# A change to a kernel

A Trainium2 kernel in raw Bass. Each change is traced through the code before it is run; then its result is given, and at the end why.

## The inputs

From the reference program:

~~~python
kernel_name = 'mk_seq_preln_d1_jaxref_r8_e315f4'
~~~

The reference program's inputs, by name, type and shape:

~~~text
L0_attn_x: float32 [1, 2048, 128]
L0_attn_W_in: float32 [576, 128]
L0_attn_dw_weight: float32 [256, 4]
L0_attn_dw_bias: float32 [256]
L0_attn_W_bc: float32 [4096, 256]
L0_attn_W_out: float32 [128, 256]
L0_attn_skip: float32 [256]
L0_attn_A_log: float32 [32, 32]
L0_attn_dt_bias: float32 [32]
L0_ffn_W1: float32 [512, 128]
L0_ffn_b1: float32 [512]
L0_ffn_W2: float32 [128, 512]
L0_ffn_b2: float32 [128]
L0_ffn_scale: float32 []
~~~

## The kernel

This version passes the check below. Parts that the changes do not touch are left out, as marked.

~~~python
from contextlib import ExitStack
import numpy as np
import concourse.bass as bass
from concourse import mybir
F32 = mybir.dt.float32
BF16 = mybir.dt.bfloat16
ALU = mybir.AluOpType
ACT = mybir.ActivationFunctionType
P = 128
T = 2048
DM = 128
DI = 256
# ... lines 13 to 16 left out
FF = 512
L = 32
M = L // 2
TB = 256
NB = T // TB
CH = TB // L
G = NH // 4
# ... lines 24 to 35 left out
def mixer_kernel(nc, a):
    with ExitStack() as ctx:
        def sb(name, shape, dt=F32):
            return ctx.enter_context(nc.sbuf_tensor(name, shape, dt))
        def sem(name):
            return ctx.enter_context(nc.semaphore(name))
# ... lines 42 to 53 left out
        ident = sb("ident", [P, P])
# ... lines 55 to 66 left out
        x1_flat = xn_flat[:, 0:T]
        x1 = x1_flat.rearrange("p (i d) -> p i d", d=DM)
# ... lines 69 to 128 left out
        w2 = wv[:, 2048 + FF:2048 + 2 * FF].rearrange("p (b o) -> p b o", b=4)
        b2b = wv[:, 3072:3200]
# ... lines 131 to 133 left out
        xn2T = bt.rearrange("p l a -> p (l a)")
        lt = (coef, w_conv[:, :, :].rearrange("p k i -> p (k i)"))
        ps = ctx.enter_context(nc.psum_tensor("ps", [P, 8, 512], F32))
# ... lines 137 to 184 left out
        ec = sem("ec")
# ... lines 186 to 201 left out
        x1_ready = sem("x1_ready")
        ffn_w = sem("ffn_w")
# ... lines 204 to 209 left out
        norm_dve = sem("norm_dve")
# ... lines 211 to 219 left out
        o_mm = sem("o_mm")
        o_step = sem("o_step")
        o_last = sem("o_last")
        x1b = sem("x1b")
        stored = sem("stored")
        REC = 2 * 2 * M
        EH = 14
        EC = 2 * EH
# ... lines 228 to 232 left out
        UA = NB - 2
        UE = NB - 5
# ... lines 235 to 237 left out
        PRO_PAR = PRO_EXP + 14
        PRO_SPLIT = PRO_PAR + 8
        PRO_ACT = 1 + 4 + 4 + 4
        def two_ways(tile, after, before, r):
            which, at = after
            v = tile[:, which, :, at, r] if len(tile.shape) == 5 else tile[:, which, at, r]
            w = tile[:, before[0], :, before[1], r] if len(tile.shape) == 5 else tile[:, before[0], before[1], r]
# ... lines 245 to 251 stand in the diff
            return ps[:, 4 if u < UE else 2 + u % 2, 0:TB]
        block = ctx.enter_context(nc.Block())
        head = [(w_in, a["w_in"]), (ident, a["ident"]), (coef, a["sel"]), (a_ch, a["A_ch"]), (conv_b, a["conv_b"]), (skip, a["skip"])]
        rest = [(band, a["band"]), (causal, a["causal"]), (w_out, a["w_out"])]
        NHEAD = len(head) + 6
        NREST = len(rest)
        @block.sync
        def _(sp):
            sp.dma_start(xin, a["x"].rearrange("(i p) d -> p i d", p=P)).then_inc(x_loaded, 16)
            for dst, src in head:
                full = dst[:, :] if len(dst.shape) == 2 else dst[:, :, :]
                sp.dma_start(full, src).then_inc(head_loaded, 16)
            sp.dma_start(dt_bias[:, :], a["dt_bias"].partition_broadcast(P)).then_inc(head_loaded, 16)
            sp.dma_start(w_conv[:, :, :].rearrange("p k i -> p (k i)"),
                         a["conv_w"].partition_broadcast(P)).then_inc(head_loaded, 16)
            for r in range(0, P, NH):
                sp.dma_start(a_exp[r:r + 32, :], a["A_log"]).then_inc(head_loaded, 16)
            for dst, src in rest:
                full = dst[:, :] if len(dst.shape) == 2 else dst[:, :, :]
                sp.dma_start(full, src).then_inc(w_loaded, 16)
            xtiles = a["x"].rearrange("(b i p) d -> b p i d", i=2, p=P)
            def weights(b, gh):
                for q in (2, 3, 0, 1):
                    if not isinstance(b, int) or b or gh:
                        sp.wait_ge(w_mm, 16 * b + 8 * gh - 8 + LAST_USE[q])
                    sp.dma_start(w_ring[:, q, :], a["w_bc"][4 * gh + q]).then_inc(w_slot[q], 16)
            weights(0, 0)
            x4_blocks, x4b_blocks = (a[n].rearrange("p (b t) -> b p t", t=TB) for n in ("x4", "x4b"))
            sp.wait_ge(pro_act, PRO_ACT - 3)
            sp.dma_start(x4[:, :], xT4[:, 0:TB]).then_inc(x4_ready, 16)
            sp.wait_ge(pro_act, PRO_ACT)
            sp.dma_start(a["x4"], xT4).then_inc(x4_stored, 16)
            sp.wait_ge(pro, PRO_SPLIT - 4)
            for k in range(3):
                sp.dma_start(x4b[NH * k:NH * k + NH, :], xsplit[k][0:NH, 0:TB]).then_inc(x4b_ready, 16)
            sp.wait_ge(pro, PRO_SPLIT)
            for k in range(3):
                sp.dma_start(a["x4b"][NH * k:NH * k + NH, :], xsplit[k][0:NH, :]).then_inc(x4_stored, 16)
            def residual_rows(b):
                sp.wait_ge(x1_ready, b + 1)
                sp.dma_start(xt[:, :, :], xtiles[b]).then_inc(xt_loaded, 16)
            def steps_of(b):
                sp.wait_ge(d_mm, 2 * b)
                sp.dma_start(x4[:, :], x4_blocks[b]).then_inc(x4_ready, 16)
                sp.wait_ge(x4_stored, 64)
                sp.wait_ge(dtv_mm, b)
                sp.dma_start(x4b[:, :], x4b_blocks[b]).then_inc(x4b_ready, 16)
            sp.wait_ge(x4_stored, 64)
# ... lines 300 to 309 left out
            sp.wait_ge(w_mm, 16 * NB - 8 + max(LAST_USE[2:]))
            sp.dma_start(w1, a["w1"]).then_inc(ffn_w, 16)
            sp.dma_start(w2, a["w2"]).then_inc(ffn_w, 16)
            sp.dma_start(b2b, a["b2"].partition_broadcast(P)).then_inc(ffn_w, 16)
            sp.dma_start(b1, a["b1"]).then_inc(ffn_w, 16)
            sp.dma_start(scale, a["scale"].partition_broadcast(P)).then_inc(ffn_w, 16)
            sp.wait_ge(d_mm, 2 * NB)
            sp.wait_ge(val_mm, NB)
            sp.wait_ge(norm_act, 1)
            for i in range(2):
                sp.dma_start(lt[i][0:1, :].rearrange("o (t d) -> o t d", d=DM),
                             xn2[1 + 8 * i:9 + 8 * i, 0, 0, :]).then_inc(lt_moved, 16)
# ... lines 322 to 331 stand in the diff
        def _(pe):
            def value(b, bank=7):
                pe.wait_ge(raw_ready, 16 * b)
                for half in range(2):
                    for tap in range(KC):
                        mm = pe.matmul(ps[:, bank, TB * half:TB * half + TB], w_conv[:, tap, P * half:P * half + P],
# ... lines 338 to 340 left out
            def gate(b):
                pe.wait_ge(raw_ready, 16 * b + 16)
                for half in range(2):
                    col = DI + P * half
                    mm = pe.matmul(ps[:, 6, TB * half:TB * half + TB], w_in[:, col:col + P],
                                   xn_flat[:, HALO:][:, bass.ds(b * (HALO + TB), TB)], start=True, stop=True)
                mm.then_inc(gate_mm, 1)
            def d_rows(b, gh, bank=6):
# ... lines 349 to 353 left out
                elif bank == 6:
                    pe.wait_ge(d_out, 2 * b + 1)
                for g4 in range(4):
                    g = 4 * gh + g4
                    mm = pe.matmul(ps[:, bank + g4 // 2, TB * (g4 % 2):TB * (g4 % 2) + TB],
                                   coef[:, P * g:P * g + P], x4[:, :], start=True, stop=True)
                mm.then_inc(d_mm, 1)
            def dt_rows(b):
                pe.wait_ge(x4b_ready, 16 * b + 48)
                pe.wait_ge(ec, EC * b)
# ... lines 364 to 369 left out
            def dt_inner(b):
                pe.wait_ge(coef_used, 10 * b + 10)
                for half in range(2):
                    mm = pe.matmul(ps[:, 3, TB * half:TB * half + TB], sel_in[:, P * half:P * half + P], x4b[:, :],
                                   start=True, stop=True)
                mm.then_inc(dtv_mm, 1)
            def product(b, gh, u):
# ... lines 377 to 386 left out
                for i in range(2):
                    g4 = 2 * pair + i
                    for half in range(2):
                        mm = pe.matmul(ps[:, 6 + u % 2, TB * i:TB * i + TB], weights[:, half, P * g4:P * g4 + P],
                                       V[:, half, :], start=(half == 0), stop=(half == 1))
                mm.then_inc(w_mm, 1)
            def sums(b, gh, m):
                if m == 0:
                    if gh == 0:
                        pe.wait_ge(x1_ready, b)
# ... lines 397 to 399 left out
                for i in range(2):
                    for u in (2 * m, 2 * m + 1):
                        q, pair = UNITS[u]
                        col = 28 - 16 * (q // 2) - 8 * pair - 4 * i
                        mm = pe.matmul(ps[32 * (q % 2):32 * (q % 2) + 32, 4, 0:TB], band[:, col:col + 32],
# ... lines 405 to 407 left out
            def scale(b, k):
# ... lines 409 to 414 left out
                elif k == 1:
                    pe.wait_ge(ub_ready, 4 * b + 4)
                    pe.wait_ge(dtv_used, b + 1)
                else:
                    pe.wait_ge(ec, EC * b + FREE[k])
# ... lines 420 to 424 left out
            def own_values(b):
                pe.wait_ge(vt_ready, b + 1)
                for gh in range(2):
                    for r in range(4):
                        for j in range(4):
                            g4 = (j + r) % 4
                            col = CH * DH * (4 * gh + g4)
                            mm = pe.matmul(ps[32 * j:32 * j + 32, 2, col:col + CH * DH],
                                           ident[:, 32 * g4:32 * g4 + 32], VT[:, gh, :, DH * j:DH * j + DH],
                                           start=True, stop=True)
                mm.then_inc(ub_mm, 1)
            def chunk_inputs(b, gh):
                pe.wait_ge(et_ready, 4 * b + 2 * gh + 2)
                pe.wait_ge(ub_ready, 4 * b + 4)
                if gh == 0:
                    pe.wait_ge(x1_ready, b + 1)
                else:
                    pe.wait_ge(gm_ready, 3 * b + 2)
                for c in range(CH):
                    for comp in range(2):
                        for g4 in range(4):
                            gc = (4 * gh + g4) * CH + c
                            col = 4 * DH * (2 * c + comp)
                            mm = pe.matmul(ps[32 * g4:32 * g4 + 32, 5, col:col + 4 * DH], ET[:, comp, gc, :],
                                           ub[:, gc, :], start=True, stop=True)
                mm.then_inc(k_mm, 1)
            def inputs_moved(b, gh):
                pe.wait_ge(kraw_ready, 2 * b + gh + 1)
                by_group = ps[:, 5, :].rearrange("p (a g d) -> p a g d", g=4, d=DH)
                for r in range(4):
                    for j in range(4):
                        g4 = (j + r) % 4
                        mm = pe.matmul(by_group[32 * j:32 * j + 32, :, g4, :], ident[:, 32 * g4:32 * g4 + 32],
                                       kraw[:, :, DH * j:DH * j + DH], start=True, stop=True)
                mm.then_inc(kin_mm, 1)
            def scores(b, gh, part):
                if part == 0:
                    pe.wait_ge(ec, EC * b + EH * gh + EH)
                    pe.wait_ge(ec_pool, EP * b + 4 * gh + 4)
                    pe.wait_ge(kin_ready, 2 * b + gh + 1)
                    if gh == 1 and b + 1 < NB:
                        pe.wait_ge(coef_used, 10 * b + 20)
                elif part == 2 and gh == 0:
                    pe.wait_ge(gm_ready, 3 * b + 1)
                pe.sem_inc(begun, 1)
                for k in range(8 * part, 8 * part + 8):
                    gc, bank = HG * gh + k, 5 if gh == 0 else k // 16
                    for comp in range(2):
                        for j in range(4):
                            rows = slice(32 * j, 32 * j + 32)
                            mm = pe.matmul(ps[rows, bank, L * (k % 16):L * (k % 16) + L], EF[comp][rows, gc, :],
                                           C_rows[rows, comp, gc // CH, gc % CH, :], start=(comp == 0), stop=(comp == 1))
                if part == 3 or (part == 1 and (gh == 0 or b + 1 == NB)):
                    mm.then_inc(g_mm, 1)
            def out_rows(g, c):
                return ps[32 * (g % 4):32 * (g % 4) + 32, 5, (g // 4) * TB + c * L:(g // 4) * TB + c * L + L]
            def outputs_local(b, halves=(0, 1)):
                if 0 in halves:
                    pe.wait_ge(sv_ready, 2 * b + 2)
                    pe.wait_ge(gm_ready, 3 * b + 2)
                    for half in range(2):
                        pe.matmul(ps[:, 5, TB * half:TB * half + TB], ident[:, :], SV[:, half, :], start=(half == 0), stop=False)
                if 1 in halves:
                    pe.wait_ge(gm_ready, 3 * b + (3 if b + 1 < NB else 4))
                for c in range(CH):
                    for gh in halves:
                        for g in range(4 * gh, 4 * gh + 4):
                            gc = g * CH + c
                            mm = pe.matmul(out_rows(g, c), ub[:, gc, :], GM[gh][:, gc % HG, :], start=False, stop=False)
                if 1 in halves:
                    mm.then_inc(local_mm, 1)
            def outputs_state(b, first):
                pe.wait_ge(vb_ready, 8 * b + first + 5)
                for c in range(first, first + 4):
                    for g in range(G):
                        pe.matmul(out_rows(g, c), vb[:, c % 4, 0, g, :], C_rows[:, 0, g, c, :], start=False, stop=False)
                        mm = pe.matmul(out_rows(g, c), vb[:, c % 4, 1, g, :], C_rows[:, 1, g, c, :], start=False,
                                       stop=(c == CH - 1 and g >= 4))
                    mm.then_inc(y_mm, 1)
            def projection(b):
                pe.wait_ge(root, 2 * b + 4 if not isinstance(b, int) or b + 1 < NB else 2 * NB)
                pe.wait_ge(yg_step, 2 * b + 2)
                if b + 1 == NB:
                    pe.wait_ge(o_step, UE)
                for i in range(2):
                    for half in range(2):
                        mm = pe.matmul(ps[:, 4, DM * i:DM * i + DM], YG[:, half, P * i:P * i + P], w_out[:, half, :],
                                       start=(half == 0), stop=(half == 1))
                mm.then_inc(out_mm, 1)
            def outer_products():
                def token(t):
                    i = (t - 1) % 8
                    return lt[(t - 1) // 8][0:1, DM * i:DM * i + DM]
                pe.wait_ge(lt_moved, 32)
                pe.wait_ge(raw_ready, 16 * NB)
                for r in range(4):
                    pe.matmul(ps[:, 7, DM * r:DM * r + DM], token(2 + 2 * r), token(1 + 2 * r), start=True, stop=True)
                pe.wait_ge(gate_ready, NB)
                for r in range(4):
                    out = ps[:, 6, :].rearrange("p (q o) -> p q o", q=4)[:, :, 32 * r:32 * r + 32]
                    mm = pe.matmul(out, token(10 + 2 * r), token(9 + 2 * r).rearrange("o (k q) -> o q k", q=4),
                                   start=True, stop=True)
# ... lines 527 to 533 stand in the diff
                else:
                    pe.wait_ge(norm_dve, 2 * (u - UA) + 2)
# ... lines 536 to 574 stand in the diff
                product(b, 1, 1)
                if before:
                    chunk_inputs(b - 1, 1)
                product(b, 1, 2)
                sums(b, 1, 0)
                if before:
                    inputs_moved(b - 1, 1)
                dt_inner(b)
                if before:
                    scores(b - 1, 1, 0)
                product(b, 1, 3)
                if before:
                    scores(b - 1, 1, 1)
                product(b, 1, 4)
                sums(b, 1, 1)
                if before:
                    scores(b - 1, 1, 2)
                product(b, 1, 5)
                if before:
                    scores(b - 1, 1, 3)
                product(b, 1, 6)
                sums(b, 1, 2)
                if before:
                    outputs_local(b - 1)
                    outputs_state(b - 1, 0)
                product(b, 1, 7)
                own_values(b)
                if before:
                    outputs_state(b - 1, 4)
# ... lines 604 to 606 left out
            def second_half(b, before, after):
# ... lines 608 to 610 left out
                if before:
                    projection(b - 1)
# ... lines 613 to 621 left out
                chunk_inputs(b, 0)
                scale(b, 5)
                inputs_moved(b, 0)
                scores(b, 0, 0)
                scores(b, 0, 1)
# ... lines 627 to 629 left out
                scores(b, 0, 2)
                scale(b, 7)
                product(b + 1, 0, 3)
                scores(b, 0, 3)
# ... lines 634 to 639 left out
                product(b + 1, 0, 7)
                sums(b + 1, 0, 3)
            def last_half(b):
                outer_products()
                scale(b, 2)
                turn_tokens(0)
                turn_tokens(1)
# ... lines 647 to 696 stand in the diff
                pe.wait_ge(pro, PRO_XN + i)
                pe.transpose(psf[:, DM * i:DM * i + DM], xin[:, i, :], ident[:, :]).then_inc(pro_pe, 1)
            for i in range(TT):
                pe.wait_ge(pro_act, 1 + i // 4 + 1)
                mm = pe.matmul(psf[:, 2048 + 64 * i:2048 + 64 * i + 64],
                               xn_pad[:, i // 2, HALO + P * (i % 2):HALO + P * (i % 2) + P],
                               w_in[:, 2 * DI:], start=True, stop=True)
            mm.then_inc(pro_pe, 1)
            pe.wait_ge(pro, PRO_PAR)
            for i in range(TT):
                mm = pe.transpose(psf[:, P * i:P * i + P], par[:, i].rearrange("p k h -> p (k h)"), ident[:, :])
# ... lines 708 to 729 left out
        def _(act):
            def d_copy(b, gh, bank=6):
# ... lines 732 to 734 left out
                act.activation(d_rows_of[:, HG * gh:HG * gh + HG, 1:].rearrange("p (g c) l -> p g l c", c=CH),
                               over_time(psf[:, 512 * bank:512 * bank + 1024]), ACT.Copy).then_inc(d_out, 1)
# ... lines 737 to 739 left out
            def products_turned(b):
                act.wait_ge(pd_ready, b + 1)
                if not isinstance(b, int) or b:
                    act.wait_ge(ec, EC * b - EH + 2)
                act.activation(pd[:, :, :], d_rows_of.rearrange("p a l -> p l a"), ACT.Copy).then_inc(pd_turned, 1)
# ... lines 745 to 747 left out
            def inverse_products(b):
                act.wait_ge(ln_ready, b + 1)
                if not isinstance(b, int) or b:
                    act.wait_ge(ec, EC * b - EH + 11)
# ... lines 752 to 754 left out
            def value(b, bank=7):
# ... lines 756 to 759 left out
                for half in range(2):
                    act.activation(V[:, half, :], ps[:, bank, TB * half:TB * half + TB], ACT.Silu,
                                   bias=conv_b[:, half:half + 1]).then_inc(v_ready, 1)
            def gate(b):
                act.wait_ge(gate_mm, b + 1)
                act.wait_ge(yg_step, 2 * b)
                act.activation(by_chunk_rows(GS[:, :, :].rearrange("p h t -> p (h t)")), over_time(ps[:, 6, :]),
                               ACT.Silu).then_inc(gate_ready, 1)
            def skipped(b):
# ... lines 769 to 771 left out
                for half in range(2):
                    act.activation(SV[:, half, :].rearrange("p (c l) -> p l c", l=L),
                                   V[:, half, :].rearrange("p (l c) -> p l c", c=CH), ACT.Copy,
                                   scale=skip[:, half:half + 1]).then_inc(sv_ready, 1)
            def square(b, gh, u):
# ... lines 777 to 779 left out
                elif u == 0 and (not isinstance(b, int) or b or gh):
                    act.wait_ge(nrm_mm, 8 * b + 4 * gh)
                act.activation(sq[:, u % 3, :], ps[:, 6 + u % 2, :], ACT.Square).then_inc(sq_ready, 1)
            def copy_out(b, gh, u):
                q, pair = UNITS[u]
                if not isinstance(b, int) or b:
                    if u == 0:
                        act.wait_ge(ec_pool, EP * b - EP + 4 * gh + 4)
                    elif u == 4:
                        act.wait_ge(g_mm, 3 * b - 1 + gh)
                act.activation(raw[:, q, gh, 512 * pair:512 * pair + 512], ps[:, 6 + u % 2, :],
                               ACT.Copy).then_inc(raw_ready, 1)
# ... lines 792 to 795 left out
            def roots(b, part):
# ... lines 797 to 799 left out
                act.activation(rt[0:64, :], ps[0:64, 4, 0:TB], ACT.Sqrt).then_inc(root, 1)
                act.wait_ge(root, 2 * b + part + 1)
                act.activation(rt[0:64, :], rt[0:64, :], ACT.Identity, bias=guard[0:64, :]).then_inc(rt_step, 1)
            def split_scales(b, part):
                if not isinstance(b, int) or b:
                    act.wait_ge(r_mm, 8 * b + 4 * part - 4)
                for i, src in enumerate((rt_hi, rt_mid)):
                    act.wait_ge(split, 10 * b + 5 * part + 1 + 2 * i)
                    for k in range(2):
                        act.activation(rt3[NH * i:NH * i + NH, part, k, :], src[NH * k:NH * k + NH, :],
                                       ACT.Copy).then_inc(rt3_ready, 1)
            def own_values(b):
# ... lines 812 to 814 left out
                for j in range(4):
                    rows = slice(32 * j, 32 * j + 32)
                    act.activation(ub[rows, :, DH * j:DH * j + DH], ps[rows, 2, :].rearrange("p (a d) -> p a d", d=DH),
                                   ACT.Copy).then_inc(ub_ready, 1)
            def chunk_inputs(b, gh):
                act.wait_ge(k_mm, 2 * b + gh + 1)
                act.wait_ge(kin_mm, 2 * b + gh)
                if b >= 2:
                    act.wait_ge(ln_var, 2 * b - 2)
                act.activation(kraw[:, :, :], ps[:, 5, :].rearrange("p (a m) -> p a m", m=4 * DH),
                               ACT.Copy).then_inc(kraw_ready, 1)
            def inputs_moved(b, gh):
                act.wait_ge(kin_mm, 2 * b + gh + 1)
                act.wait_ge(st_ready, 18 * b + 1)
                act.activation(kin[:, :, :, 4 * gh:4 * gh + 4, :].rearrange("p c k g d -> p c k (g d)"),
                               ps[:, 5, :].rearrange("p (c k m) -> p c k m", c=CH, k=2), ACT.Copy).then_inc(kin_ready, 1)
            def spread_states(b, c):
                act.wait_ge(st_ready, 18 * b + 2 * c + 9)
                if c or not isinstance(b, int) or b:
                    act.wait_ge(y_mm, 8 * b + c)
                for j in range(4):
                    rows = slice(32 * j, 32 * j + 32)
                    act.activation(vb[rows, :, :, :, DH * j:DH * j + DH].rearrange("p c k g d -> p (c k g) d"),
                                   hist[rows, c:c + 4].rearrange("p c k g d -> p (c k g) d"),
                                   ACT.Copy).then_inc(vb_ready, 1)
            def token_stats(u):
                act.wait_ge(x1_ready, u + 2)
                for i in range(2):
                    t = 2 * u + i
                    act.activation(kraw[:, 4 * i:4 * i + 4, :].rearrange("p a m -> p (a m)"), x1[:, t, :], ACT.Identity,
                                   scale=-1.0 / DM, accum_out=ln_mv[:, t, 0:1]).then_inc(ln_sum, 1)
                for i in range(2):
                    t = 2 * u + i
                    act.wait_ge(ln_sum, t + 1)
                    act.activation(kraw[:, 8 + 4 * i:12 + 4 * i, :].rearrange("p a m -> p (a m)"), x1[:, t, :], ACT.Square,
                                   bias=ln_mv[:, t, 0:1], accum_out=ln_mv[:, t, 1:2]).then_inc(ln_var, 1)
            def token_roots():
                act.wait_ge(ln_var, 2 * UA)
                act.activation(ln_rstd[:, 0:2 * UA], ln_mv[:, 0:2 * UA, 1], ACT.Sqrt, bias=ln_guard[:, :],
                               scale=1.0 / DM).then_inc(root2, 1)
            def normed(u, i0=0):
                act.wait_ge(rstd_ready, 1)
                if u == 0:
                    act.wait_ge(w_mm, 16 * NB - 8 + max(LAST_USE[2:]))
                elif u >= 3:
                    act.wait_ge(lt_moved, 32)
                    act.wait_ge(turned2, u - 2)
                for i in range(i0, 2 if u or i0 else 1):
                    t = 2 * u + i
                    act.activation(xn2[:, u % 3, i, :], x1[:, t, :], ACT.Identity, bias=ln_off[:, t:t + 1],
                                   scale=ln_rstd[:, t:t + 1]).then_inc(norm_act, 1)
            def tokens_turned(u):
# ... lines 867 to 874 stand in the diff
                    act.activation(hT[:, u % 2, hb, :], hidden_rows(u, hb), ACT.Gelu,
# ... lines 876 to 882 stand in the diff
                    chunk_inputs(b - 1, 1)
                rows_out(b, 1, 2, 3)
                if before:
                    inputs_moved(b - 1, 1)
                rows_out(b, 1, 3, 4)
                if before:
                    spread_states(b - 1, 0)
# ... lines 890 to 892 left out
                if b + 1 == NB:
                    token_roots()
                    normed(0)
                if before:
                    spread_states(b - 1, 4)
# ... lines 898 to 904 left out
            def second_half(b):
# ... lines 906 to 912 left out
                chunk_inputs(b, 0)
                inputs_moved(b, 0)
# ... lines 915 to 917 left out
            def last_half(b):
                skipped(b)
                gate(b)
                normed(0, 1)
                normed(1)
                tokens_turned(0)
                tokens_turned(1)
                split_scales(b, 1)
                gelu(0)
# ... lines 927 to 955 stand in the diff
                rows_out(b, 0, 2, 3)
                logarithms(b)
                rows_out(b, 0, 3, 4)
                inverse_products(b)
                rows_out(b, 0, 4, 8)
                roots(b, 0)
            act.wait_ge(pro, 2 * TT + 1)
            act.activation(ln_rstd[:, :], ln_mv[:, :, 1], ACT.Sqrt).then_inc(pro_act, 1)
            for k in range(4):
                act.wait_ge(pro_pe, 4 * k + 4)
                act.activation(xn_pad[:, 2 * k:2 * k + 2, HALO:].rearrange("p b (l c) -> p b l c", c=CH),
                               by_chunk_rows(ps[:, k, :]), ACT.Copy).then_inc(pro_act, 1)
# ... lines 968 to 974 left out
            for k in range(4):
                act.activation(xT4[:, 512 * k:512 * k + 512], ps[:, k, :], ACT.Copy).then_inc(pro_act, 1)
# ... lines 977 to 994 left out
        def _(pool):
            def sheared(b, gh):
                ec_of, own = EC * b + EH * gh, EP * b + 4 * gh
                pool.wait_ge(ec, ec_of + 6)
                pool.tensor_tensor(by_chunk_rows(raw[:, 0, gh]), over_time(T0), over_time(E[:, 1, gh]),
                                   ALU.subtract).then_inc(ec_pool, 1)
                pool.wait_ge(ec, ec_of + 7)
                pool.tensor_tensor(by_chunk_rows(raw[:, 1, gh]), over_time(E[:, 0, gh]), over_time(T1),
                                   ALU.subtract).then_inc(ec_pool, 1)
            def added(b, gh):
                ec_of = EC * b + EH * gh
                pool.wait_ge(y_mm, 8 * b)
                for comp, part in enumerate((T0, T1)):
                    pool.wait_ge(ec, ec_of + 13 + comp)
                    pool.tensor_tensor(by_chunk_rows(C[:, comp, gh]), over_time(part), over_time(raw[:, 3 - comp, gh]),
                                       ALU.add).then_inc(ec_pool, 1)
            def split_scales(b, part):
# ... lines 1012 to 1016 left out
                pool.tensor_tensor(rt_hi[0:64, :], own, one[0:64, 0:1].broadcast_to([64, TB]), ALU.mult).then_inc(split, 1)
# ... lines 1018 to 1020 left out
                pool.tensor_tensor(rt_mid[0:64, :], own, one[0:64, 0:1].broadcast_to([64, TB]), ALU.mult).then_inc(split, 1)
# ... lines 1022 to 1029 left out
            def states(b):
                pool.wait_ge(st_ready, 18 * b + 1)
                pool.wait_ge(psi_ready, 10 * b + 10)
                for i in range(2):
                    m = across[:, i, :, :, 0].unsqueeze(3).broadcast_to([P, 2, G, DH])
                    pool.tensor_tensor(part[:, i], carry[:, :], m, ALU.mult).then_inc(st_step, 1)
                for i, src in enumerate((part[:, 0], part[:, 1])):
                    pool.wait_ge(st_step, 26 * b + 1 + i)
                    pool.tensor_tensor(st[0][:, i], src[:, 0], src[:, 1], ALU.add).then_inc(st_ready, 1)
                pool.wait_ge(kin_ready, 2 * b + 2)
                for c in range(CH):
                    pool.wait_ge(st_ready, 18 * b + 2 * c + 3)
                    pool.tensor_tensor(st_t[:, :], st[c][:, :], kin[:, c], ALU.add).then_inc(st_step, 1)
                    pool.wait_ge(st_step, 26 * b + 3 * c + 3)
                    for i, dst in enumerate((st_z, st_s)):
                        step = across[:, i, :, :, c + 1] if c + 1 < CH else to_end[:, i, :, :, CH]
                        m = step.unsqueeze(3).broadcast_to([P, 2, G, DH])
                        pool.tensor_tensor(dst[:, :], st_t[:, :], m, ALU.mult).then_inc(st_step, 1)
                    for i, src in enumerate((st_z, st_s)):
                        pool.wait_ge(st_step, 26 * b + 3 * c + 4 + i)
                        pool.tensor_tensor(st[c + 1][:, i], src[:, 0], src[:, 1], ALU.add).then_inc(st_ready, 1)
            def links(b):
# ... lines 1052 to 1054 left out
                last = pi[:, L].rearrange("p (g c) -> p g c", c=CH).unsqueeze(1).broadcast_to([P, 2, G, CH])
                by_chunk = "p k (g c) -> p k g c"
                w_end, s_end, w_0, s_0 = (q[:, :, at].rearrange(by_chunk, c=CH) for at in (L, 0) for q in (Z, S))
                pool.tensor_tensor(to_end[:, 0, :, :, 1:], w_end, last, ALU.mult).then_inc(psi_ready, 1)
# ... lines 1059 to 1077 left out
            pool.tensor_tensor(w_conv[:, :, :], w_conv[:, :, :], w_in[:, 0:DI].unsqueeze(1).broadcast_to([P, KC, DI]), ALU.mult).then_inc(zeroed, 1)
# ... lines 1079 to 1109 left out
        def _(dve):
# ... lines 1111 to 1142 left out
            def recursion(b, between):
                dve.wait_ge(coef_used, 10 * b + 10)
                for k in range(M):
                    if k in between:
                        between[k](b)
                    on, back = M + k, M - 1 - k
# ... lines 1149 to 1165 left out
            def turn_values(b):
                dve.wait_ge(v_ready, 2 * b + 2)
                dve.wait_ge(dtv_mm, b + 1)
                dve.tensor_tensor(by_chunk_rows(VD), over_time(V[:, :, :].rearrange("p a b -> p (a b)")),
                                  over_time(ps[:, 3, :]), ALU.mult).then_inc(dtv_used, 1)
# ... lines 1171 to 1189 left out
            def operands(b, gh, after_e=lambda: None, after_t=lambda: None, after_scale=lambda: None):
                n, r = EC * b + EH * gh, 8 * b + 4 * gh
                A, B = over_time(slot(0)), over_time(slot(1))
                def step(out, x, y):
                    dve.tensor_tensor(out, x, y, ALU.mult).then_inc(ec, 1)
                dve.wait_ge(r_mm, r + 1)
                step(slot(0), raw[:, 0, gh], slot(0))
                dve.wait_ge(ec, n + 1)
                step(A, A, steps(pd, gh, 0))
                dve.wait_ge(ec, n + 2)
# ... lines 1200 to 1209 left out
                dve.wait_ge(ec, n + 5)
# ... lines 1211 to 1217 left out
                dve.wait_ge(ec, n + 8)
# ... lines 1219 to 1221 left out
                dve.wait_ge(ec, n + 10)
# ... lines 1223 to 1225 left out
                dve.wait_ge(ec, n + 11)
# ... lines 1227 to 1233 left out
            def mask_scores(b, part):
                dve.wait_ge(g_mm, 3 * b + part + 1)
                if part < 2:
                    gm, scored = GM[0][:, 16 * part:16 * part + 16], ps[:, 5, :]
                elif b + 1 < NB:
                    gm, scored = GM[1], slot(0)
                else:
                    gm, scored = GM[1][:, 16 * (part - 2):16 * (part - 2) + 16], ps[:, part - 2, :]
                dve.tensor_tensor(gm, scored.rearrange("p (a l) -> p a l", l=L),
                                  causal[:, :].unsqueeze(1).broadcast_to([P, gm.shape[1], L]), ALU.mult).then_inc(gm_ready, 1)
            def gated(b):
                dve.wait_ge(y_mm, 8 * b + 8)
                dve.wait_ge(out_mm, b)
                dve.wait_ge(gate_ready, b + 1)
                dve.tensor_tensor(YG[:, :, :].rearrange("p h t -> p (h t)"), ps[:, 5, :],
                                  GS[:, :, :].rearrange("p h t -> p (h t)"), ALU.mult).then_inc(yg_step, 2)
            def residual(b):
                dve.wait_ge(out_mm, b + 1)
                dve.wait_ge(xt_loaded, 16 * b + 16)
                dve.tensor_tensor(x1_flat[:, bass.ts(b, TB)], ps[:, 4, 0:TB], xt[:, :, :].rearrange("p i d -> p (i d)"),
                                  ALU.add).then_inc(x1_ready, 1)
            def token_scales():
                m = slice(0, 2 * UA)
# ... lines 1257 to 1259 left out
                dve.wait_ge(ln_sum, 2 * UA)
                dve.tensor_tensor(ln_off[:, m], ln_mv[:, m, 0], ln_rstd[:, m], ALU.mult).then_inc(rstd_ready, 1)
            def mixed_weights():
                dve.wait_ge(outer, 1)
                dve.wait_ge(ffn_w, 80)
                dve.scalar_tensor_tensor(out=w1, in0=ps[:, 7, :], scalar=scale, in1=w1, op0=ALU.mult,
                                         op1=ALU.add).then_inc(ffn_ready, 1)
                dve.scalar_tensor_tensor(out=w2, in0=ps[:, 6, :].rearrange("p (b o) -> p b o", b=4), scalar=scale,
                                         in1=w2, op0=ALU.mult, op1=ALU.add).then_inc(ffn_ready, 1)
            def unit_stats(u):
                n = 6 * (u - UA)
                dve.wait_ge(x1_ready, u + 2)
                for i in range(2):
                    dve.bn_stats(tok_stats[:, i, :], x1[:, 2 * u + i, :]).then_inc(ln2, 1)
# ... lines 1274 to 1278 left out
                dve.tensor_scalar(v, v, LN_EPS, None, ALU.add).then_inc(ln2, 1)
            def unit_normed(u):
                m = slice(2 * u, 2 * u + 2)
                dve.wait_ge(root2, u - UA + 2)
                dve.reciprocal(ln_rstd[:, m], ln_rstd[:, m]).then_inc(ln2, 1)
                dve.wait_ge(ln2, 6 * (u - UA) + 6)
                dve.wait_ge(turned2, u - 2)
                for i in range(2):
                    t = 2 * u + i
                    dve.tensor_scalar(xn2[:, u % 3, i, :], x1[:, t, :], ln_mv[:, t, 0:1], ln_rstd[:, t:t + 1],
                                      ALU.subtract, ALU.mult).then_inc(norm_dve, 1)
# ... lines 1290 to 1310 stand in the diff
                ins.then_inc(pro, 1)
                dve.wait_ge(pro, count[0])
            dve.wait_ge(x_loaded, 16)
            for i in range(TT):
                dve.bn_stats(ln_stats[:, i, :], xin[:, i, :]).then_inc(pro, 1)
            for i in range(TT):
                dve.wait_ge(pro, i + 1)
# ... lines 1318 to 1320 left out
            link(dve.tensor_scalar(ln_mv[:, :, 1], ln_mv[:, :, 1], LN_EPS, None, ALU.add))
# ... lines 1322 to 1335 left out
            link(dve.tensor_tensor(coef[rows, :].rearrange("p (h n) -> p h n", n=NS),
                                   coef[rows, :].rearrange("p (h n) -> p h n", n=NS),
                                   a_exp[rows, :].unsqueeze(1).broadcast_to([32, NH, NS]), ALU.mult))
            dve.wait_ge(pro_pe, TT + 1)
            pp = psf[:, 2048:3072].rearrange("p (i k h) -> p i k h", k=2, h=NH)
            dtb = dt_bias[:, :].unsqueeze(1).broadcast_to([P, TT, NH])
            link(dve.tensor_tensor(tmpf[:, 2], pp[:, :, 0], dtb, ALU.add))
# ... lines 1343 to 1349 left out
            link(dve.tensor_scalar(t2, v, 2.0, None, ALU.add))
# ... lines 1351 to 1355 left out
            for c, factor in ((2.0 / 5, t2), (2.0 / 3, t2), (2.0, v)):
                link(dve.scalar_tensor_tensor(out=t3, in0=t3, scalar=c, in1=factor, op0=ALU.add, op1=ALU.mult))
# ... lines 1358 to 1361 left out
            link(dve.tensor_scalar(cc, w, 1.0, None, ALU.add))
# ... lines 1363 to 1372 left out
            dve.sem_inc(x1_ready, 1)
            def block_steps(b, before, after):
                def after_e(gh):
                    if gh == 0 and before:
                        residual(b - 1)
                    elif gh == 1:
                        if after:
                            running_products(b + 1)
                            mask_scores(b, 0)
                def after_t(gh):
# ... lines 1383 to 1386 left out
                    elif not after:
                        mask_scores(b, 0)
                hooks = {2: lambda b: row_scales(b, 0), 5: turn_values} if before else {11: lambda b: row_scales(b, 0), 12: lambda b: split_first(), 13: turn_values}
                if before:
                    hooks[8] = lambda b: mask_scores(b - 1, 2)
                    hooks[15] = lambda b: gated(b - 1)
# ... lines 1393 to 1400 left out
                operands(b, 1, after_e=lambda: after_e(1), after_t=lambda: after_t(1), after_scale=lambda: mask_scores(b, 1))
                turn_b(b, 1)
            dve.wait_ge(w_loaded, 16 * NREST)
            running_products(0)
            block_steps(0, False, True)
            for b in range(1, NB - 1):
                block_steps(b, True, True)
# ... lines 1408 to 1433 stand in the diff
           "w1": (DM, FF), "w2": (P, 4, DM), "b1": (P, 4), "b2": (DM,), "scale": (1,),
           "sel": (P, NH * NS), "band": (P, 60), "ident": (P, P), "causal": (P, L)}
def kernel(**inputs):
    import numpy as _np
    import concourse.bacc as _bacc
    from concourse.bass_utils import run_bass_kernel_spmd as _run
# ... lines 1440 to 1447 left out
    arrays = {
        "x": f["L0_attn_x"].reshape(T, DM), "w_in": win, "w_bc": wbc,
        "w_out": f["L0_attn_W_out"].T.reshape(2, P, DM).swapaxes(0, 1),
# ... lines 1451 to 1453 left out
        "w1": f["L0_ffn_W1"].T, "w2": f["L0_ffn_W2"].T.reshape(4, P, DM).swapaxes(0, 1),
# ... lines 1455 to 1457 left out
        "ident": _np.eye(P, dtype=_np.float32),
# ... lines 1459 to 1469 left out
    args["y"] = nc.dram_tensor("out_y", (T, DM), F32, kind="ExternalOutput").ap()
    mixer_kernel(nc, args)
    r = _run(nc, [feed], core_ids=[0])
    return r.results[0]["out_y"].reshape(1, T, DM)
~~~

## The check

Each version is built for the chip and then run in the instruction-level simulator with its race detector on. The run must end, and the outputs must be finite and agree with the reference within bounds. A version can fail by a data race, a semaphore race, a deadlock, NaN or inf, wrong values, a read of memory that it has not written, or a refusal by the build. The simulator fills memory that was never written with NaN and refuses most reads of bytes that still belong to an earlier tile.

## Change 1, to the kernel above

~~~diff
--- before.py
+++ after.py
@@ -245,7 +245,7 @@
             dims = [list(d) for d in v.ap]
             return bass.AP(v.tensor, v.offset, [dims[0], [w.offset - v.offset, 2]] + dims[1:])
         def turned(u):
-            return ps[:, 4, TB * u:TB * u + TB] if u < 2 else ps[:, 6, 0:TB]
+            return ps[:, 4, TB * (u % 2):TB * (u % 2) + TB] if u < 2 or u + 1 == NB else ps[:, 6, 0:TB]
         def hidden_rows(u, hb):
             return ps[:, (0 if u + 1 == NB else 6) + hb // 2, TB * (hb % 2):TB * (hb % 2) + TB]
         def results(u):
@@ -322,10 +322,7 @@
             residual_rows(NB - 1)
             yd = a["y"].rearrange("(i p) d -> p i d", p=P)
             for u in range(NB):
-                if u < UE:
-                    sp.wait_ge(o_step, u + 1)
-                else:
-                    sp.wait_ge(o_last, u - UE + 1)
+                sp.wait_ge(o_last, u + 1)
                 sp.dma_start(yd[:, 2 * u:2 * u + 2, :], x1[:, 2 * u:2 * u + 2, :]).then_inc(stored, 16)
             sp.wait_ge(stored, 16 * NB)
         @block.tensor
@@ -527,7 +524,7 @@
                 mm.then_inc(outer, 1)
             def turn_tokens(u):
                 pe.wait_ge(x1_ready, NB if u + 1 < NB else NB + 1)
-                if u >= 2:
+                if 2 <= u < NB - 1:
                     pe.wait_ge(h_ready, 4 * u - 2)
                 if u < UA:
                     pe.wait_ge(norm_act, 2 * u + 2)
@@ -536,39 +533,29 @@
                 for i in range(2):
                     mm = pe.transpose(turned(u)[:, DM * i:DM * i + DM], xn2[:, u % 3, i, :], ident[:, :])
                 mm.then_inc(turned2, 1)
-            def hidden(u):
+            def hidden(u, parts=(0, 1)):
                 pe.wait_ge(copied2, u + 1)
                 if u == 0:
                     pe.wait_ge(ffn_ready, 2)
-                for hb in range(4):
+                for hb in range(2 * parts[0], 2 * parts[-1] + 2):
                     if 0 < u < NB - 1:
                         pe.wait_ge(h_ready, 4 * u - 2 + 2 * (hb // 2))
                     pe.matmul(hidden_rows(u, hb), w1[:, P * hb:P * hb + P],
                               xn2T[:, TB * u:TB * u + TB], start=True, stop=True).then_inc(h_mm, 1)
-            def residual_added(u):
+            def back(u):
                 if u == 0:
-                    pe.wait_ge(ffn_w, 80)
                     pe.wait_ge(copied2, 2)
                 elif u < UE:
                     pe.wait_ge(o_step, u)
+                elif u < UE + 2:
+                    pe.wait_ge(ec, EC * NB)
                 else:
-                    pe.wait_ge(x1_ready, NB + 1)
-                    pe.wait_ge(o_last, u - UE - 1)
-                out = results(u)
-                pe.matmul(out, ident[:, :], x1_flat[:, TB * u:TB * u + TB], start=True, stop=False)
-                pe.matmul(out.rearrange("p (i d) -> p i d", d=DM), ident[:, :],
-                          b2b.unsqueeze(1).broadcast_to([P, 2, DM]), start=False, stop=False)
-            def back(u):
-                alone = UE <= u < NB - 1
-                if alone and u < UE + 2:
-                    pe.wait_ge(ec, EC * NB)
-                elif alone:
-                    pe.wait_ge(o_last, u - UE - 1)
+                    pe.wait_ge(o_last, u - 1)
                 for hb in range(4):
                     pe.wait_ge(h_ready, 4 * u + hb + 1)
                     for i in range(2):
                         mm = pe.matmul(results(u)[:, DM * i:DM * i + DM], hT[:, u % 2, hb, P * i:P * i + P],
-                                       w2[:, hb, :], start=(alone and hb == 0 and i == 0), stop=(hb == 3 and i == 1))
+                                       w2[:, hb, :], start=(hb == 0 and i == 0), stop=(hb == 3 and i == 1))
                 mm.then_inc(o_mm, 1)
             def first_half(b, before):
                 product(b, 1, 0)
@@ -647,50 +634,47 @@
                 scale(b, 3)
                 hidden(0)
                 scale(b, 4)
-                residual_added(0)
                 back(0)
                 chunk_inputs(b, 0)
-                hidden(1)
+                hidden(1, (0,))
+                inputs_moved(b, 0)
                 scale(b, 5)
-                inputs_moved(b, 0)
                 scores(b, 0, 0)
                 scores(b, 0, 1)
                 scale(b, 6)
+                hidden(1, (1,))
                 scale(b, 7)
                 scores(b, 0, 2)
                 scores(b, 0, 3)
-                residual_added(1)
                 back(1)
                 turn_tokens(2)
                 hidden(2)
-                residual_added(2)
-                back(2)
                 chunk_inputs(b, 1)
                 turn_tokens(3)
+                inputs_moved(b, 1)
+                back(2)
+                scores(b, 1, 0)
                 hidden(3)
-                inputs_moved(b, 1)
+                scores(b, 1, 1)
                 back(3)
-                scores(b, 1, 0)
                 turn_tokens(4)
-                scores(b, 1, 1)
+                outputs_local(b, (0,))
+                outputs_state(b, 0)
+                scores(b, 1, 2)
                 hidden(4)
-                outputs_local(b, (0,))
-                scores(b, 1, 2)
+                scores(b, 1, 3)
                 back(4)
+                outputs_local(b, (1,))
+                outputs_state(b, 4)
                 turn_tokens(5)
-                scores(b, 1, 3)
-                outputs_state(b, 0)
+                projection(b)
                 hidden(5)
-                outputs_local(b, (1,))
                 turn_tokens(6)
                 back(5)
-                outputs_state(b, 4)
                 hidden(6)
-                projection(b)
-                back(6)
-                residual_added(NB - 1)
                 turn_tokens(NB - 1)
                 hidden(NB - 1)
+                back(6)
                 back(NB - 1)
             pe.wait_ge(head_loaded, 16 * NHEAD)
             for i in range(TT):
@@ -867,8 +851,8 @@
                 act.wait_ge(turned2, max(u + 1, 2))
                 act.wait_ge(rec_a, REC * NB)
                 act.activation(xn2T[:, TB * u:TB * u + TB], turned(u), ACT.Copy).then_inc(copied2, 1)
-            def gelu(u):
-                for hb in range(4):
+            def gelu(u, parts=(0, 1)):
+                for hb in range(2 * parts[0], 2 * parts[-1] + 2):
                     act.wait_ge(h_mm, 4 * u + 2 * (hb // 2) + 2)
                     if u >= 2:
                         act.wait_ge(o_mm, u - 1)
@@ -876,7 +860,7 @@
                                    bias=b1[:, hb:hb + 1]).then_inc(h_ready, 1)
             def tokens_out(u):
                 act.wait_ge(o_mm, u + 1)
-                act.activation(x1_flat[:, TB * u:TB * u + TB], results(u), ACT.Copy).then_inc(o_step, 1)
+                act.activation(xn2T[:, TB * u:TB * u + TB], results(u), ACT.Copy).then_inc(o_step, 1)
             def first_half(b, before):
                 rows_out(b, 1, 0, 2)
                 if before:
@@ -927,29 +911,30 @@
                 normed(2)
                 tokens_out(0)
                 chunk_inputs(b, 0)
-                gelu(1)
+                gelu(1, (0,))
                 inputs_moved(b, 0)
+                gelu(1, (1,))
                 normed(3)
                 tokens_out(1)
                 tokens_turned(2)
                 gelu(2)
+                chunk_inputs(b, 1)
+                inputs_moved(b, 1)
                 normed(4)
                 tokens_out(2)
-                chunk_inputs(b, 1)
-                gelu(3)
-                inputs_moved(b, 1)
-                normed(5)
                 act.wait_ge(ln2, 5)
                 act.activation(ln_rstd[:, 2 * UA:2 * UA + 2], ln_mv[:, 2 * UA:2 * UA + 2, 1], ACT.Sqrt).then_inc(root2, 1)
+                gelu(3)
+                normed(5)
+                spread_states(b, 0)
+                spread_states(b, 4)
                 gelu(4)
-                spread_states(b, 0)
                 gelu(5)
-                spread_states(b, 4)
-                gelu(6)
                 act.activation(junk[:, 0:1], ln_guard[:, :], ACT.Sqrt)
                 act.wait_ge(ln2, 11)
                 act.activation(ln_rstd[:, 2 * UA + 2:], ln_mv[:, 2 * UA + 2:, 1], ACT.Sqrt).then_inc(root2, 1)
                 act.activation(junk[:, 1:2], ln_guard[:, :], ACT.Gelu)
+                gelu(6)
                 gelu(NB - 1)
             def next_block(b):
                 products_turned(b)
@@ -1290,21 +1275,22 @@
             def tokens_turned(u):
                 dve.wait_ge(turned2, u + 1)
                 dve.tensor_copy(xn2T[:, TB * u:TB * u + TB], turned(u)).then_inc(copied2, 1)
-            def bias_added(u):
+            def tokens_out(u):
+                x = x1_flat[:, TB * u:TB * u + TB]
                 if u < UA:
                     dve.wait_ge(norm_act, 2 * u + 2)
                 else:
-                    dve.wait_ge(norm_dve, 2)
-                x = x1[:, 2 * u:2 * u + 2]
-                dve.tensor_tensor(x, x, b2b.unsqueeze(1).broadcast_to([P, 2, DM]), ALU.add).then_inc(x1b, 1)
-            def tokens_out(u):
-                dve.wait_ge(o_mm, u + 1)
-                x = x1_flat[:, TB * u:TB * u + TB]
-                if u + 1 < NB:
-                    dve.wait_ge(x1b, u - UE + 1)
-                    dve.tensor_tensor(x, results(u), x, ALU.add).then_inc(o_last, 1)
+                    dve.wait_ge(norm_dve, 2 * (u - UA) + 2)
+                dve.tensor_tensor(x.rearrange("p (i d) -> p i d", d=DM), x.rearrange("p (i d) -> p i d", d=DM),
+                                  b2b.unsqueeze(1).broadcast_to([P, 2, DM]), ALU.add).then_inc(x1b, 1)
+                dve.wait_ge(x1b, u + 1)
+                if u < UE:
+                    dve.wait_ge(o_step, u + 1)
+                    y = xn2T[:, TB * u:TB * u + TB]
                 else:
-                    dve.tensor_copy(x, results(u)).then_inc(o_last, 1)
+                    dve.wait_ge(o_mm, u + 1)
+                    y = results(u)
+                dve.tensor_tensor(x, y, x, ALU.add).then_inc(o_last, 1)
             count = [0]
             def link(ins):
                 count[0] += 1
@@ -1408,26 +1394,25 @@
             block_steps(NB - 1, True, False)
             last = NB - 1
             unit_stats(last - 1)
-            bias_added(3)
+            tokens_out(0)
+            tokens_out(1)
             tokens_turned(3)
             unit_normed(last - 1)
+            tokens_out(2)
+            mask_scores(last, 2)
             tokens_out(3)
             tokens_turned(4)
-            mask_scores(last, 2)
-            bias_added(4)
+            mask_scores(last, 3)
             tokens_out(4)
+            gated(last)
             tokens_turned(5)
-            mask_scores(last, 3)
-            bias_added(5)
-            bias_added(6)
-            tokens_turned(6)
-            tokens_out(5)
-            gated(last)
             residual(last)
             unit_stats(last)
+            tokens_turned(6)
             unit_normed(last)
+            tokens_out(5)
             tokens_turned(last)
-            tokens_out(last - 1)
+            tokens_out(6)
             tokens_out(last)
 _SHAPES = {"x": (T, DM), "w_in": (DM, 2 * DI + 2 * NH), "w_bc": (2 * NQ, P, 8 * P), "w_out": (P, 2, DM),
            "conv_w": (KC * DI,), "conv_b": (P, 2), "skip": (P, 2), "dt_bias": (NH,), "A_log": (NH, NS), "A_ch": (P, G),
~~~

### Trace

1. Hunks in diff order.
   - `turned(u)`: u=7 moves from bank 6 to bank 4, columns 256:512.
   - SP: stores wait only on `o_last`.
   - `turn_tokens`: the `h_ready` wait is dropped for u=7.
   - `hidden`/`gelu` gain `parts`.
   - `residual_added` is removed. `back` takes over its bank waits and its `start`.
   - PE `last_half` is reordered.
   - ACT `tokens_out` now writes `xn2T` instead of `x1_flat`, and ACT `last_half` is reordered.
   - DVE: `bias_added` is folded into `tokens_out`, which now covers all eight units, and the tail is reordered.

2. Constants: NB=8, UA=6, UE=3, EC=28, last b=7. `results(u)` gives bank 4 for u=0,1,2, then banks 3,2,3,2,3 for u=3..7. `turned` gives bank 4 halves for u=0,1, bank 6 for 2..6, and bank 4 upper half for 7. `hidden_rows` gives banks 6/7, or 0/1 for u=7.

3. Is turn 7 in bank 4 safe against projection(7), which writes bank 4 columns 0:256, and the DVE read in `residual`? `pe.wait_ge(x1_ready, NB if u + 1 < NB else NB + 1)` waits for 9. The initial `sem_inc` plus eight residuals makes 9, so the read is over. The dropped `h_ready` wait guarded bank 6, which turn 7 no longer touches. Projection itself waits `o_step` 3, so ACT's third copy from bank 4 has ended.

4. What waits went with `residual_added`? They were `ffn_w` 80, `copied2` 2, `o_step` u, `x1_ready` 9 and `o_last`. PE no longer reads b2b or x1. `w2` is still covered by `hidden(0)` waiting `ffn_ready` 2, since DVE waits `ffn_w` 80 before those increments. Unit by unit in `back`:
   - u=0: `copied2` 2, so ACT has read both halves of bank 4.
   - u=1,2: `o_step` 1,2, so the previous bank-4 result has been copied.
   - u=3,4: `ec` 224, so `operands` has finished on DVE.
   - u=5: `o_last` 4, which is `tokens_out(3)`, bank 3.
   - u=6: `o_last` 5, bank 2.
   - u=7: `o_last` 6, bank 3.

   DVE now increments `o_last` once per unit in order 0..7, so every number matches the previous user of the bank.

5. Accumulation in `back`: start is true at hb=0,i=0 only. The Trainium skill's PSUM page says such a matmul clears the bits of the whole bank over the quadrants it writes. The i=1 half at hb=0 therefore overwrites and later hb add. Nothing else is live in these banks at that moment, so the sums are right.

6. Does ACT's write of `xn2T` columns u destroy tokens still being read? `tokens_out(u)` waits `o_mm` u+1, and `back(u)` follows every part of `hidden(u)` on PE; the skill states that matmuls complete in program order. For u=1 both parts precede `back(1)`. DVE reads the copy after `o_step` u+1. These bytes already held `xn2T`, behind `rec_a`. bt's declaration is not printed, but the same tile already feeds the matmul with `w1`.

7. DVE `tokens_out`: the in-place bias needs the readers of x1[u] gone. For u<6, `norm_act` 2u+2 counts both `normed` reads; for u=6,7 `norm_dve` 2,4 does. `x1b` u+1 matches the call order 0..7, closing the same-engine read after write. Inputs are SBUF/SBUF from partition 0, or one PSUM plus one SBUF, which is legal. The value is x1 + b2 + FFN, once each. b2b's load is awaited in `mixed_weights`; its call site is not printed, but nothing in the tail calls it, so it comes earlier on DVE.
   Does gate(7) still need those columns of `xn_flat`? Its block begins at column 7·(HALO+TB), at least 1792. Units 0..6 end at 1792, and unit 7 is only written after projection.

8. Split unit 1: `hidden(1,(0,))` waits `h_ready` 2 and raises `h_mm` to 6; `gelu(1,(0,))` waits exactly 6. `hidden(1,(1,))` waits `h_ready` 4 and raises `h_mm` to 8; `gelu(1,(1,))` waits 8. PE reaches the second part after `scores(b,0,0)`, which needs `kin_ready` 15 from ACT's `inputs_moved(b,0)`; ACT runs that before the second part, so no circle. Moving PE `inputs_moved` ahead of `scale(b,5)` needs only ACT's `kraw_ready`.

9. Middle of the tail. PE: hidden 2, chunk_inputs 1, turn 3, inputs_moved 1, back 2, scores, hidden 3. ACT: gelu 2, chunk_inputs 1, inputs_moved 1, normed 4, tokens_out 2, sqrt, gelu 3. Turn 3 wants `norm_act` 8 and `h_ready` 10, both produced before ACT needs turn 3. DVE: tokens_turned 3, then unit_normed 6 waiting `root2` 2. ACT's sqrt needs `ln2` 5 (unit_stats already done) and back 2, which is ahead of hidden 3. Hidden 3 wants `copied2` 4, which DVE gives before `unit_normed`. No loop.
   `copied2` moves from ACT to DVE, but turn 3 follows hidden 2, which waited `copied2` 3, so the increments are ordered.

10. State part: spread 0 and spread 4 stand before gelu 4. Spread 4 waits `y_mm` 60, given by `outputs_state(b,0)`, now ahead of hidden 4. That needs spread 0 only. Scores(1,2..3) use bank 1 while mask 2 reads bank 0. `tokens_out(3)` needs back 3, which needs gelu 3, ahead of the spreads. `outputs_local(b,(1,))` waits `gm_ready` 25 from mask 3, which DVE runs before `tokens_out(4)`. Bank 5's only start is the first identity matmul, and the eighth `y_mm` still comes last.

11. End: turn 5 comes before projection; projection waits `yg_step` 16 from `gated`, which DVE runs before `tokens_turned(5)`. Hidden 5, then turn 6 on `h_ready` 22 from gelu 5. DVE residual, unit_stats 7 (`ln2` 11), turned 6, unit_normed 7 on `root2` 3; ACT's sqrt follows gelu 5, which needs only hidden 5 and `o_mm` 4. Back 5 on `o_last` 4, tokens_out 5, hidden 6, turn 7 on `norm_dve` 4, turned 7, hidden 7. Banks 0/1 were released by both masks. Back 6 waits `h_ready` 28: gelu 6 stands before gelu 7. Back 7 follows. Everything drains.

12. Slots: `unit_normed(7)` writes xn2 slot 1 after `turned2` 5, which is turn 4. `normed(5)` waits turn 2. hT is guarded by `o_mm` u-1. SP's `o_last` u+1 follows the final x1 write.

13. Forecast: no fault survives. The riskiest new access is turn 7 in bank 4 beside projection, closed by the `x1_ready` NB+1 wait; next is the `xn2T` overwrite, closed by `o_mm`. What remains uncertain lies in lines not printed.

Verdict before the run: it passes the check (chance of passing: 88 in 100).

### Result

The version passed the check. It also gave the right result on a Trainium2 chip.

## Why change 1 passed

A near version deadlocked:

~~~text
DeadlockException: Deadlock detected!
simulate(): machine quiescent with 16 timeline(s) still parked — deadlock:
  Core 0: PE waits for ACT, ACT waits for PE.
  Core 0: PE is stuck at I-8764 (EventSemaphore, just before kernel.py:472): kin_ready (Sem158
~~~

From that version to this one:

~~~diff
--- before.py
+++ after.py
@@ -852,6 +852,6 @@
                 act.wait_ge(rec_a, REC * NB)
                 act.activation(xn2T[:, TB * u:TB * u + TB], turned(u), ACT.Copy).then_inc(copied2, 1)
-            def gelu(u):
-                for hb in range(4):
+            def gelu(u, parts=(0, 1)):
+                for hb in range(2 * parts[0], 2 * parts[-1] + 2):
                     act.wait_ge(h_mm, 4 * u + 2 * (hb // 2) + 2)
                     if u >= 2:
@@ -912,6 +912,7 @@
                 tokens_out(0)
                 chunk_inputs(b, 0)
-                gelu(1)
+                gelu(1, (0,))
                 inputs_moved(b, 0)
+                gelu(1, (1,))
                 normed(3)
                 tokens_out(1)
~~~

The weakest place is the split of unit 1 between PE and ACT. PE now issues `hidden(1, (0,))`, then `inputs_moved(b, 0)`, and reaches `hidden(1, (1,))` only after `scores(b, 0, 0)`, which waits `kin_ready` for 2·7+0+1 = 15. ACT raises that value in `inputs_moved(b, 0)`. Of unit 1's `gelu`, ACT issues only `gelu(1, (0,))` before that, whose wait `4 * u + 2 * (hb // 2) + 2` is 6; `hidden(0)` gives 4 and the first part 2 more, so 6 is met. `gelu(1, (1,))`, which waits 8, stands after `inputs_moved(b, 0)`. Nothing closes a circle.

The near version has the same PE order but an unsplit `gelu(1)` before `inputs_moved(b, 0)`. At hb=2 ACT would want `h_mm` 8 while PE holds it at 6 and waits for `kin_ready`. The message shows PE stuck on `kin_ready`, with PE and ACT waiting on each other. It does not print ACT's wait; `h_mm` 8 is likely, from the differing lines. In the kernel before the change, all of `hidden(1)` preceded those scores, so an unsplit `gelu(1)` was safe.

The rule comes from the code: each engine's printed order and its waits. The message confirms the circle.

The trace in hindsight. The forecast was right. Step 8 decided it: it paired `h_mm` 6 and 8 with the two `gelu` parts and placed ACT's `inputs_moved` ahead of the second, exactly what the near version lacks. Step 13 named turn 7 in bank 4 as the riskiest access, while the near version failed at the order step 8 had closed. Step 6 rested on bt's unprinted declaration, step 7 on the unprinted call of `mixed_weights`, and step 10's "needs spread 0 only" on an unprinted starting value of `vb_ready`, since 61 is awaited. The passing run raised no complaint about any of these, and the chip's right result agrees with it.

To carry over. When one engine's work on a unit is split around a wait for another engine, check that the other engine issues the increment awaited before its consumer of the later part.
